# A change to a kernel

A Trainium2 kernel in raw Bass. Each change is traced through the code before it is run; then its result is given, and at the end why.

## The inputs

The reference program's inputs, by name, type and shape:

~~~text
x: float32 [8, 256, 128]
ctx_1024: float32 [8, 64, 128]
L0_attn_W_Q: float32 [16, 64, 128]
L0_attn_W_K: float32 [16, 64, 128]
L0_attn_W_V: float32 [16, 64, 128]
L0_attn_W_O: float32 [16, 128, 64]
L0_xattn_Wq: float32 [128, 128]
L0_xattn_bq: float32 [128]
L0_xattn_Wk: float32 [128, 128]
L0_xattn_bk: float32 [128]
L0_xattn_Wv: float32 [128, 128]
L0_xattn_bv: float32 [128]
L0_xattn_Wo: float32 [128, 128]
L0_xattn_bo: float32 [128]
L0_ffn_router_w: float32 [128, 14]
L0_ffn_rms_w: float32 [14, 128]
L0_ffn_w1: float32 [14, 128, 256]
L0_ffn_w2: float32 [14, 256, 128]
L0_ffn_rms_w_s: float32 [2, 128]
L0_ffn_w1_s: float32 [2, 128, 256]
L0_ffn_w2_s: float32 [2, 256, 128]
L1_attn_W_q: float32 [512, 128]
L1_attn_W_k: float32 [512, 128]
L1_attn_W_v: float32 [128, 128]
L1_attn_W_alpha_w: float32 [512, 128]
L1_attn_W_alpha_b: float32 [512]
L1_attn_W_o: float32 [128, 128]
L1_xattn_Wq: float32 [128, 128]
L1_ffn_router_w: float32 [64, 128]
L1_ffn_e_bias: float32 [64]
L1_ffn_Wg: float32 [64, 128, 64]
L1_ffn_Wu: float32 [64, 128, 64]
L1_ffn_Wd: float32 [64, 64, 128]
L1_ffn_SWg: float32 [128, 128]
L1_ffn_SWu: float32 [128, 128]
L1_ffn_SWd: float32 [128, 128]
~~~

## The kernel

This version passes the check below. Parts that the changes do not touch are left out, as marked.

~~~python
import math
from contextlib import ExitStack
import numpy as np
import concourse.bass as bass
from concourse import mybir
from concourse.alu_op_type import AluOpType as ALU
ACT = mybir.ActivationFunctionType
AX = mybir.AxisListType
F32 = mybir.dt.float32
F32R = mybir.dt.float32r
I32 = mybir.dt.int32
U32 = mybir.dt.uint32
# ... lines 13 to 18 left out
NC_ = N // CH
# ... lines 20 to 30 left out
LN_EPS, RMS_EPS, EPS = 1e-5, 1.1920929e-07, 1e-8
BIG = 1e30
def decoder_program(nc, a, out):
# ... lines 34 to 82 left out
    def sem(name):
        name = COUNTS_ON[name][0] if name in COUNTS_ON else name
        if name not in sems:
            sems[name] = ctx.enter_context(nc.semaphore(name))
        return sems[name]
# ... lines 88 to 91 left out
    with ctx:
# ... lines 93 to 106 left out
        mv = sb("mv", [128, T, 2])
        rs = sb("rs", [128, T])
        nm = sb("nm", [128, T])
        nb = sb("nb", [128, T])
        rs2 = sb("rs2", [128, T])
        ms = sb("ms", [128, T])
        neghalf = sb("neghalf", [128, T])
# ... lines 114 to 301 left out
        FHH = sb("FHH", [128, 4, CH], F32R, sf)
        FHL = sb("FHL", [128, 4, CH], F32R, sf)
        OT1 = U4[:, :, :].rearrange("p a c -> p (a c)")
        GW = [GI1[:, :, :].rearrange("p t d -> p (t d)").bitcast(F32), sb("GW", [128, N], F32, sf)]
        sf.close()
        NEG = -3e38
        SLOT_TOK, SLOT_GATE = bank(7)[:, 256:256 + NT], bank(7)[:, 384:384 + NT]
        RANK, TOTAL = bank(6)[:, 0:E0R * T], bank(6)[:, 256:256 + E0R * T]
        EARLY = ((0, 1, 2, 3), (4, 5), (6, 7), ())
        F_STEPS, F_RECIP, F_GROUPS = 40, 2, 23
        SP_GROUPS = ((0, 8), (8, 12), (12, 16))
        decay = nc.dram_tensor("decay", (H1 * B, S), F32, kind="Internal").ap()
        coef = nc.dram_tensor("coef", (E1, N), F32, kind="Internal").ap()
        w12f = nc.dram_tensor("w12f", (E0, 128, 2 * HID), F32, kind="Internal").ap()
        xrows = nc.dram_tensor("xrows", (N, 128), F32, kind="Internal").ap()
        yrows = nc.dram_tensor("yrows", (NT * 128, 128), F32, kind="Internal").ap()
        w3s = nc.dram_tensor("w3s", (E1 // 2, 128, 768), F32, kind="Internal").ap()
        block = ctx.enter_context(nc.Block())
        def piece(q):
            r, h = q // 2, q % 2
            return (h * 128, 128) if r == 0 else (256 + h * 256, 256)
        def scores(par, q):
            r, h = q // 2, q % 2
            c = (2 * par + r) * CH + h * (128 if r == 0 else 256)
            return PS[:, c:c + (128 if r == 0 else 256)]
        PTP = bank(4, CH, 2).rearrange("p (a c) -> p a c", a=2)[:, :, 0:384]
        UB, OB = bank(6), bank(7)
        def fold_bank(n):
            return bank(4 + n % 4)
        def bias(n, w):
            return brow[:, n * 128:n * 128 + 128].rearrange("p (o d) -> p o d", o=1).to_broadcast([128, w, 128])
        def cols(start, n):
            return slice(start, start + n) if isinstance(start, int) else ds(start, n)
        def sum_bank(t):
            return bank(4 + t // 4)[:, t % 4 * 128:t % 4 * 128 + 128]
        GATES_EXP = 9
        RANKS_AT, HOT_AT = 0, (5, 6, 8, 9)
# ... lines 339 to 362 stand in the diff
        def ln_transpose(pe, n, c, src=None, ready=None):
            for t in tiles(c):
                pe.wait_ge(sem(ready or "ln_x"), t + 1 if ready else T * n + t + 1)
                last = pe.transpose(ln_bank(n, c)[:, t % 4 * 128:t % 4 * 128 + 128], (src or X)[:, t, :], ident[:, :])
            last.then_inc(sem("ln_T"), 1)
        def ln_bank(n, c):
            return bank(c % 2 if n == 2 else c)
        def ln_hi(act, n, c):
            act.wait_ge(sem("ln_T"), NC_ * n + c + 1)
            act.activation(XTh[:, c * CH:c * CH + CH], ln_bank(n, c), ACT.Copy).then_inc(sem("ln_hi"), 1)
        def ln_lo(dve, n, c):
            dve.wait_ge(sem("ln_hi"), NC_ * n + c + 1)
            dve.tensor_tensor(XTl[:, c * CH:c * CH + CH], ln_bank(n, c), XTh[:, c * CH:c * CH + CH].bitcast(F32),
                              ALU.subtract).then_inc(sem("ln_lo"), 1)
        HALF = H1 // 2 * S
        def half(x, h):
            return x[:, h * HALF:h * HALF + HALF]
        def later(x, h):
            return half(x, h).rearrange("p (h t) -> p h t", t=S)[:, :, 1:]
        def state_input(h):
            return bank(4 + 2 * h, CH, 2)
        FW = PS[:, 0:HALF]
        def y_bank(b):
            return bank(2 + b % 2, S)
        slot_xT, slot_h, slot_hT, slot_y = bank(4, 128), bank(5, HID), bank(6, HID), bank(7, 128)
        def in_turn(first, second, behind):
            for c in range(NC_ + behind):
                if c < NC_:
                    first(c)
                if c >= behind:
                    second(c - behind)
        @block.sync
        def _(sp):
            for n in "vo":
                sp.dma_start(w64[n][:, :, :], a["w64" + n]).then_inc(sem("w_vo_in"), 16)
            sp.dma_start(ctxT[:, :], a["ctxT"]).then_inc(sem("ctx_in"), 16)
            sp.dma_start(wx[:, :, :], a["wx"]).then_inc(sem("ctx_in"), 16)
# ... lines 400 to 406 left out
            for name, dst in (("wd", wd_in), ("abias", abias), ("wo1", wo1), ("wqe", wqe), ("wr1", wr1_in),
                              ("ebias", ebias), ("wsh", wsh)):
                sp.dma_start(dst[tuple([slice(None)] * len(dst.shape))], a[name]).then_inc(sem("l1_in"), 16)
# ... lines 410 to 459 left out
            def gates_in(j, s, half):
                for e in range(2):
                    cc = slice(half * 2 * CH, half * 2 * CH + 2 * CH)
                    sp.dma_start(GW[s][64 * e:64 * e + 64, cc],
                                 coef[cols(j * 2 + e, 1), cc].to_broadcast([64, 2 * CH])).then_inc(sem(f"gates_in{s}{half}"), 16)
# ... lines 465 to 492 left out
        def _(pool):
# ... lines 494 to 497 left out
            pool.memset(neghalf[:, :], -0.5).then_inc(sem("consts"), 1)
# ... lines 499 to 514 left out
            pool.wait_ge(sem("ctx_dve"), CTX_DVE["ck_done"])
            pool.tensor_tensor(csq[:, :, :], ck[:, :, :], ck[:, :, :], ALU.mult).then_inc(sem("ctx_pool"), 1)
            pool.wait_ge(sem("ctx_dve"), CTX_DVE["kn_sum"])
            pool.tensor_tensor(kn[:, :], kn[:, :], neghalf[:, 0:B], ALU.pow).then_inc(sem("ctx_pool"), 1)
            def divide(g, k):
                slot, par = (k - 1) % 4, (k - 1) % 2
                pool.wait_ge(sem("rl_done"), g + 1)
                for r, w in ((0, 128), (1, 256)):
                    v = P[:, slot, 256 * r:256 * r + 2 * w].rearrange("p (h c) -> p h c", h=2)
                    f = rl[:, par, 2 * r:2 * r + 2].rearrange("p (h o) -> p h o", o=1).to_broadcast([128, 2, w])
                    last = pool.tensor_tensor(v, v, f, ALU.mult)
                last.then_inc(sem("norm_done"), 1)
            def split(i, m, raw, w):
                pool.wait_ge(sem(f"split_out{m % 2}"), i * SPLITS // 2 * 16 + m // 2 * 16)
                pool.tensor_tensor(WS[m % 2][:, 0:w], raw, ones[:, 0:1].to_broadcast([128, w]), ALU.mult).then_inc(sem("w_rounded"), 1)
            def split_rest(i, m, raw, w):
                pool.wait_ge(sem("w_rounded"), i * SPLITS + m + 1)
                pool.tensor_tensor(WS[m % 2][:, w:2 * w], raw, WS[m % 2][:, 0:w].bitcast(F32), ALU.subtract).then_inc(sem("split_done"), 1)
            def split_step(i, k):
                q, r = k // 4, k % 4
                m = 3 * q + min(r, 2)
                if r < 3:
                    pool.wait_ge(sem(f"raw_in{m % 2}"), i * SPLITS // 2 * 16 + m // 2 * 16 + 16)
                raw = WR[m % 2][:, 0:384]
                if r < 2:
                    split(i, m, raw, 384)
                    split_rest(i, m, raw, 384)
                elif r == 2:
                    pool.wait_ge(sem(f"split_out{m % 2}"), i * SPLITS // 2 * 16 + m // 2 * 16)
                    pool.tensor_tensor(WS[m % 2][:, 0:HID].bitcast(F32), WR[m % 2][:, 0:HID],
                                       rw[:, cols(i * 4 + q, 1)].to_broadcast([128, HID]), ALU.mult).then_inc(sem("w_rounded"), 1)
                else:
                    pool.tensor_copy(WS[m % 2][:, HID:2 * HID].bitcast(F32), WR[m % 2][:, HID:]).then_inc(sem("split_done"), 1)
            pool.wait_ge(sem("rw_in"), 16)
            pool.memset(scratch[:, 11:12], 0.0).then_inc(sem("split_done"), 2)
            with pool.Fori(0, B // 2) as i:
                for k in range(STEPS):
                    divide(i * STEPS + k, k)
                    split_step(i, k)
            divide(B * PAIRS, 0)
            for c in range(NC_):
                ln_factors(pool, 0, c)
            for s in range(2):
                pool.wait_ge(sem(f"split_out{s}"), B // 2 * SPLITS // 2 * 16)
            pool.wait_ge(sem("acc_free"), B + 2)
            pool.iota(iota128[:, :], [[1, 128]], base=0, channel_multiplier=0, allow_small_or_imprecise_dtypes=True).then_inc(sem("route_consts"), 1)
            pool.iota(iotaJ[:, :], [[1, NT]], base=0, channel_multiplier=0, allow_small_or_imprecise_dtypes=True).then_inc(sem("route_consts"), 1)
            pool.iota(iotaK[:, :], [[128, T]], base=0, channel_multiplier=0, allow_small_or_imprecise_dtypes=True).then_inc(sem("route_consts"), 1)
            pool.iota(tokid[:, :], [[128, T]], base=0, channel_multiplier=1, allow_small_or_imprecise_dtypes=True).then_inc(sem("route_consts"), 1)
            pool.memset(notfirst[:, :, :], 1.0).then_inc(sem("route_init"), 1)
            pool.memset(below[:, :], -1.0).then_inc(sem("route_init"), 1)
            pool.memset(G20[:, :, :], NEG).then_inc(sem("route_consts"), 1)
            pool.memset(RPL[:, :, :], NEG).then_inc(sem("route_consts"), 1)
            pool.wait_ge(sem("route_init"), on("route_init", 2))
            pool.memset(notfirst[:, :, 0:1], 0.0).then_inc(sem("route_consts"), 1)
            pool.affine_select(out=below[:, :], in_=below[:, :], compare_op=ALU.is_ge, fill=0.0,
                               base=0, pattern=[[-1, 128]], channel_multiplier=1).then_inc(sem("route_consts"), 1)
            for c in range(NC_):
                cc = slice(c * CH, c * CH + CH)
                pool.wait_ge(sem("q_elu"), 2 * c + 2)
                pool.tensor_tensor(SQ[:, cc], Q[:, cc], Q[:, cc], ALU.mult).then_inc(sem("q_sq"), 1)
            for c in range(NC_):
                cc = slice(4 * c, 4 * c + 4)
                ln_factors(pool, 1, c)
                pool.tensor_tensor(ms[:, cc], mv[:, cc, 1], rs[:, cc], ALU.mult).then_inc(sem("rms"), 1)
                pool.wait_ge(sem("rms"), 4 * c + 1)
                pool.tensor_tensor(ms[:, cc], ms[:, cc], rs[:, cc], ALU.mult).then_inc(sem("rms"), 1)
                pool.wait_ge(sem("rms"), 4 * c + 2)
                pool.tensor_scalar(ms[:, cc], ms[:, cc], RMS_EPS, None, ALU.add).then_inc(sem("rms"), 1)
                pool.wait_ge(sem("rms"), 4 * c + 3)
                pool.tensor_tensor(rs2[:, cc], ms[:, cc], neghalf[:, cc], ALU.pow).then_inc(sem("rms"), 1)
            pool.wait_ge(sem("tok_done"), on("tok_done", 1))
            pool.wait_ge(sem("xs_out"), on("xs_out", 16 * NC_))
            for j in range(NT):
                if j >= RING:
                    pool.wait_ge(sem("xt_ready"), on("xt_ready", j - RING + 1))
                pool.indirect_dma_start(out=XG[j % RING][:, :], out_offset=None, in_=xrows,
                                        in_offset=bass.IndirectOffsetOnAxis(ap=tok[:, j:j + 1], axis=0)).then_inc(sem(f"xg_in{j % RING}"), 16)
            def rows_back(s, c):
                for t in tiles(c):
                    pool.indirect_dma_start(out=X[:, t, :], out_offset=None, in_=yrows, compute_op=ALU.add,
                                            in_offset=bass.IndirectOffsetOnAxis(ap=pidx[:, s, t:t + 1], axis=0)).then_inc(sem(f"y{'ab'[s]}_in{c}"), 16)
            pool.wait_ge(sem("pidx_done"), on("pidx_done", 1))
            pool.wait_ge(sem("shared_added"), on("shared_added", NC_))
            for r in range(RING):
                pool.wait_ge(sem(f"ys_out{r}"), on(f"ys_out{r}", (NT - r + RING - 1) // RING * 16))
            for c in range(NC_):
                rows_back(0, c)
                if c:
                    ln_factors(pool, 2, c - 1)
                pool.wait_ge(sem(f"ya_in{c}"), on(f"ya_in{c}", 64))
                rows_back(1, c)
            ln_factors(pool, 2, NC_ - 1)
            for t in range(T):
                pool.wait_ge(sem("z_ln"), t + 1)
                pool.wait_ge(sem("z_pos"), t + 1)
                pool.tensor_tensor(ZR[:, t, :], ZR[:, t, :], ZA[:, t, :], ALU.add).then_inc(sem("z_sp"), 1)
            pool.memset(mb[:, 0:1], -BIG).then_inc(sem("d_init"), 1)
            pool.memset(db[:, 0:1], 0.0).then_inc(sem("d_init"), 1)
            pool.wait_ge(sem("ab_placed"), 4)
            pool.wait_ge(sem("ab_T"), 1)
            pool.wait_ge(sem("vp_done"), 2 * NC_)
            for k in range(2):
                pool.memset(gb[k][:, :].rearrange("p (h t) -> p h t", h=H1)[:, :, 0:1], 0.0).then_inc(sem("signed_done"), 1)
            for g in range(B):
                if g in (5, 7):
                    ln_factors(pool, 3, (g - 5) // 2)
                d, f, r0 = dfb[g % 2], gb[g % 2], r0b[g % 2]
                for h in range(2):
                    pool.wait_ge(sem("sgn_done"), 2 * g + h + 1)
                    pool.wait_ge(sem("abs_done"), 2 * g + h + 1)
                    pool.tensor_tensor(later(f, h), later(f, h), later(d, h), ALU.mult).then_inc(sem("signed_done"), 1)
                for h in range(2):
                    pool.wait_ge(sem("signed_done"), 2 * g + h + 3)
                    pool.tensor_tensor(later(f, h), later(f, h), later(r0, h), ALU.add).then_inc(sem("floor_done"), 1)
            for c in (2, 3):
                ln_factors(pool, 3, c)
            for h in range(2):
                tt = slice(8 * h, 8 * h + 8)
                pool.wait_ge(sem("es_step"), 11 + h)
                pool.tensor_tensor(SE[:, tt, :], SE[:, tt, :], el[:, tt].rearrange("p (t o) -> p t o", o=1).to_broadcast([128, 8, SC]),
                                   ALU.mult).then_inc(sem("e_prob"), 1)
            for c in range(NC_):
                ln_factors(pool, 4, c)
            pool.wait_ge(sem("x_added"), NC_ + NC_)
            pool.memset(zero[:, :], 0.0).then_inc(sem("f_init"), 1)
            pool.memset(GS[:, :, :], NEG).then_inc(sem("f_init"), 1)
            pool.memset(FR[:, :, :], NEG).then_inc(sem("f_init"), 1)
            pool.memset(scratch[:, 21:22], 0.0).then_inc(sem("fh_done"), 1)
            pool.memset(scratch[:, 22:23], 0.0).then_inc(sem("fhh_done"), 1)
            pool.memset(scratch[:, 23:24], 0.0).then_inc(sem("fhl_done"), 2)
            pool.memset(scratch[:, 1:2], 0.0).then_inc(sem("fg_done"), 2)
            pool.memset(scratch[:, 2:3], 0.0).then_inc(sem("ft_done"), 2)
            pool.memset(scratch[:, 3:4], 0.0).then_inc(sem("fdown_done"), 10)
            pool.wait_ge(sem("f_init"), 3)
            def early_product(k):
                pool.wait_ge(sem("fg_done"), k + 3)
                pool.wait_ge(sem("ft_done"), k + 3)
                pool.tensor_tensor(SG8[:, k, :], SG8[:, k, :], U4[:, k % 4, :], ALU.mult).then_inc(sem("f_early"), 1)
            for s in range(2):
                pool.tensor_copy(fsel[s][:, :, :], sel2[:, s * 2:s * 2 + 2].rearrange("p (e o) -> p e o", o=1)
                                 .to_broadcast([128, 2, 64])).then_inc(sem("f_sel"), 1)
            halves = (slice(0, 8), slice(8, 16))
            for h, tt in enumerate(halves):
                pool.wait_ge(sem("f_step"), F_RECIP * (h + 1))
                pool.tensor_tensor(SF[:, tt, :], SCo[:, tt, :], ebias[:, :].rearrange("p (o e) -> p o e", o=1)
                                   .to_broadcast([128, 8, E1]), ALU.add).then_inc(sem("f_pool"), 1)
            def shared_rest(c):
                pool.wait_ge(sem("sh_hh"), on("sh_hh", c + 1))
                if c >= 2:
                    pool.wait_ge(sem("sh_down"), on("sh_down", c - 1))
                pool.tensor_tensor(FHL[:, c % 2, :], FH[:, c % 2, :], FHH[:, c % 2, :].bitcast(F32), ALU.subtract).then_inc(sem("sh_hl"), 1)
            early_product(0)
            early_product(1)
            shared_rest(0)
            early_product(2)
            early_product(3)
            shared_rest(1)
            for h, tt in enumerate(halves):
                pool.wait_ge(sem("f_step"), F_GROUPS + h)
                g8 = lambda x: x[:, tt, :].rearrange("p t (g e) -> p (t g) e", e=8)
                pool.tensor_tensor(g8(FM), g8(SF), gm[:, tt, :].rearrange("p t (g o) -> p (t g) o", o=1)
                                   .to_broadcast([128, 64, 8]), ALU.mult).then_inc(sem("f_mask"), 1)
                pool.wait_ge(sem("f_mask"), h + 1)
                pool.tensor_tensor(FM[:, tt, :], FM[:, tt, :], zero[:, 0:1].rearrange("p (t o) -> p t o", o=1)
                                   .to_broadcast([128, 8, E1]), ALU.add).then_inc(sem("f_pool"), 1)
            early_product(4)
            early_product(5)
            shared_rest(2)
            early_product(6)
            early_product(7)
            shared_rest(3)
            for h, tt in enumerate(halves):
                pool.wait_ge(sem("f_hi"), h + 1)
                pool.tensor_tensor(GI1[:, tt, 64:128], FM[:, tt, :], GI1[:, tt, 0:64].bitcast(F32), ALU.subtract).then_inc(sem("gates_split"), 1)
            for c in range(NC_):
                ln_factors(pool, 5, c)
        @block.scalar
        def _(act):
            def fold_high(n):
                act.wait_ge(sem("fold"), n + 1)
                dst = (NVh if n < 4 else Mh)[:, n % 4 * CH:n % 4 * CH + CH]
                act.activation(dst, fold_bank(n), ACT.Copy, scale=1.0 if n < 4 else -1.0 / math.sqrt(DH)).then_inc(sem("fold_hi"), 1)
            for n in range(4):
                fold_high(n)
            act.wait_ge(sem("ctx_dve"), CTX_DVE["ck_biased"])
            act.activation(ce[:, :, :], ck[:, :, :], ACT.Exp).then_inc(sem("ctx_act"), 1)
            act.activation(wqh[:, :], wx[:, 3, :], ACT.Copy).then_inc(sem("ctx_act"), 1)
            for n in range(4, 8):
                fold_high(n)
            def split_x(b, slot):
                act.activation(xh[slot][:, :], xall[:, ds(b * S, S)] if not isinstance(b, int) else xall[:, b * S:b * S + S],
                               ACT.Copy).then_inc(sem("xh_done"), 1)
            act.wait_ge(sem("xT_in"), 16)
            act.wait_ge(sem("consts"), 8)
            split_x(0, 0)
            act.wait_ge(sem("ctx_pool"), CTX_POOL["kn_done"])
            act.wait_ge(sem("ctx_pe"), CTX_PE["g2_ready"])
            for b in range(B):
                src = bank(2 + b % 2)[:, b // 2 * 128:b // 2 * 128 + 128]
                act.activation(G2[:, b, :], src, ACT.Copy, scale=kn[:, b:b + 1]).then_inc(sem("ctx_act"), 1)
            def exps(g, k):
                par, slot = (k - 1) % 2, (k - 1) % 4
                for q in range(4):
                    c, w = piece(q)
                    act.wait_ge(sem("masked"), g * 4 + q + 1)
                    last = act.activation(P[:, slot, c:c + w], P[:, slot, c:c + w], ACT.Exp, scale=-1.0,
                                          bias=mn[:, par, q:q + 1], accum_out=ls[:, par, q:q + 1])
                last.then_inc(sem("exp_done"), 1)
            with act.Fori(0, B // 2) as i:
                for k in range(STEPS):
                    g = i * STEPS + k
                    act.wait_ge(sem("u_ready"), g + 1)
                    act.activation(Uh[:, :], UB, ACT.Copy).then_inc(sem("u_hi"), 1)
                    exps(g, k)
                    act.wait_ge(sem("vo_ready"), g + 1)
                    t, q4 = k % 2, k % 8 // 2
                    act.activation(VO[:, t, 4 * q4:4 * q4 + 4, :], UB, ACT.Copy).then_inc(sem("vo_done"), 1)
                    if k in (4, 12):
                        split_x(i * 2 + (1 if k == 4 else 2), 1 if k == 4 else 0)
            exps(B * PAIRS, 0)
            in_turn(lambda c: ln_norm(act, 0, c), lambda c: ln_hi(act, 0, c), 1)
            for c in range(NC_):
                act.wait_ge(sem("q_pe"), c + 1)
                act.activation(EQ[:, c * CH:c * CH + CH], bank(4 + c), ACT.Exp, bias=bq[:, 0:1]).then_inc(sem("q_act"), 1)
            for c in range(NC_):
                act.wait_ge(sem("q_pe"), NC_ + c + 1)
                act.activation(RQ[:, c * CH:c * CH + CH], bank(c), ACT.Ln, scale=float(DX)).then_inc(sem("q_act"), 1)
            for c in range(NC_):
                act.wait_ge(sem("q_act"), NC_ + c + 1)
                act.activation(RQ[:, c * CH:c * CH + CH], RQ[:, c * CH:c * CH + CH], ACT.Exp, scale=-0.5).then_inc(sem("q_act"), 1)
            def norm_and_scale(c):
                ln_norm(act, 1, c)
                act.wait_ge(sem("rms"), 4 * c + 4)
                for t in tiles(c):
                    act.wait_ge(sem("ln_x"), T + t + 1)
                    act.activation(XS[:, t, :], X[:, t, :], ACT.Copy, scale=rs2[:, t:t + 1]).then_inc(sem("xs_done"), 1)
            def scaled_T(c):
                act.wait_ge(sem("ln_T"), NC_ + c + 1)
                act.activation(XTs[:, c * CH:c * CH + CH], bank(c), ACT.Copy).then_inc(sem("ln_hi"), 1)
            in_turn(norm_and_scale, scaled_T, 1)
            for n in range(16):
                act.wait_ge(sem("up_ready"), n + 1)
                if n >= 4:
                    act.wait_ge(sem("down_done"), n - 3)
                act.activation(Hf[:, n % 4, :], bank(4 + n % 2), ACT.Silu).then_inc(sem("sg_done"), 1)
                if n == GATES_EXP:
                    act.wait_ge(sem("lg_sub"), 1)
                    act.activation(Lg[:, :, :], Lg[:, :, :], ACT.Exp).then_inc(sem("lg_exp"), 1)
            act.wait_ge(sem("gslot_done"), on("gslot_done", 1))
            def slot_silu(j):
                act.wait_ge(sem("hs_ready"), on("hs_ready", j + 1))
                if j >= 2:
                    act.wait_ge(sem("ht_ready"), on("ht_ready", j - 1))
                act.activation(hS[j % 2][:, :], slot_h, ACT.Silu).then_inc(sem("hs_done"), 1)
            def slot_out(j):
                act.wait_ge(sem("yt_ready"), on("yt_ready", j + 1))
                if j >= RING:
                    act.wait_ge(sem(f"ys_out{j % RING}"), on(f"ys_out{j % RING}", j // RING * 16))
                act.activation(Y[j % RING][:, :], slot_y, ACT.Copy, scale=gslot[:, j:j + 1]).then_inc(sem("yt_done"), 1)
            for i in range(NT + 3):
                if i < NC_:
                    act.wait_ge(sem("down_done"), 16)
                    act.activation(OT[:, i * CH:i * CH + CH], bank(i), ACT.Copy).then_inc(sem("sums_out"), 1)
                if 1 <= i < NT + 1:
                    slot_silu(i - 1)
                if i >= 3:
                    slot_out(i - 3)
            def query_and_decay(t):
                act.wait_ge(sem("dq_ready"), t + 1)
                if t >= 2:
                    act.wait_ge(sem("pr_done"), t - 1)
                act.activation(QS[:, t % 2, :], bank(4 + t % 2), ACT.Copy).then_inc(sem("qs_done"), 1)
                act.wait_ge(sem("dz_ready"), t + 1)
# ... lines 789 to 910 left out
        def _(dve):
# ... lines 912 to 916 left out
            def fold_rest(n):
                dve.wait_ge(sem("fold_hi"), n + 1)
                cols = slice(n % 4 * CH, n % 4 * CH + CH)
# ... lines 920 to 1004 left out
            for c in range(NC_):
                cc = slice(c * CH, c * CH + CH)
                dve.wait_ge(sem("q_act"), c + 1)
                dve.tensor_scalar(EQ[:, cc], EQ[:, cc], 1.0, -1.0, ALU.min, ALU.add).then_inc(sem("q_elu"), 1)
                dve.wait_ge(sem("q_elu"), 2 * c + 1)
                dve.scalar_tensor_tensor(Q[:, cc], bank(4 + c), bq[:, 0:1], EQ[:, cc], ALU.add, ALU.max).then_inc(sem("q_elu"), 1)
            dve.memset(tiny[:, :], 1e-37)
            dve.memset(abr[:, :].bitcast(F32), 0.0).then_inc(sem("wr1"), 1)
            dve.memset(onesr[:, :].bitcast(F32), 1.0).then_inc(sem("l1_split"), 1)
            dve.wait_ge(sem("l1_in"), 16 * 7)
            dve.memset(wr1h[:, :].bitcast(F32), 0.0).then_inc(sem("wr1"), 1)
            dve.memset(wr1l[:, :].bitcast(F32), 0.0).then_inc(sem("wr1"), 1)
            dve.wait_ge(sem("wr1"), 3)
            dve.tensor_copy(wr1h[:, 0:E1], wr1_in[:, :]).then_inc(sem("wr1"), 1)
            dve.tensor_copy(wdh[:, :], wd_in[:, :]).then_inc(sem("wr1"), 1)
            dve.tensor_copy(wshh[:, :], wsh[:, :]).then_inc(sem("wr1"), 1)
            dve.tensor_copy(abr[0:1, :], abias[:, :]).then_inc(sem("wr1"), 1)
            dve.wait_ge(sem("wr1"), 7)
            dve.tensor_tensor(abr[32:33, :], abias[:, :], abr[0:1, :].bitcast(F32), ALU.subtract).then_inc(sem("l1_split"), 1)
            dve.tensor_tensor(wr1l[:, 0:E1], wr1_in[:, :], wr1h[:, 0:E1].bitcast(F32), ALU.subtract).then_inc(sem("l1_split"), 1)
            dve.tensor_tensor(wdl[:, :], wd_in[:, :], wdh[:, :].bitcast(F32), ALU.subtract).then_inc(sem("l1_split"), 1)
            dve.tensor_scalar(wo1e[:, :], wo1[:, :], EPS / 2, None, ALU.mult)
            dve.tensor_tensor(wshl[:, :], wsh[:, :], wshh[:, :].bitcast(F32), ALU.subtract).then_inc(sem("l1_split"), 1)
            for c in range(NC_):
                cc = slice(c * CH, c * CH + CH)
                dve.wait_ge(sem("q_sq"), c + 1)
                dve.wait_ge(sem("q_act"), 2 * NC_ + c + 1)
                dve.tensor_tensor(Q[:, cc], Q[:, cc], RQ[:, cc], ALU.mult).then_inc(sem("q_done"), 1)
            for c in range(NC_):
                dve.wait_ge(sem("ln_T"), c + 1)
                dve.tensor_tensor(X[:, 4 * c:4 * c + 4, :], X[:, 4 * c:4 * c + 4, :], bias(2, 4), ALU.add).then_inc(sem("bo_added"), 1)
            def add_bank(c, b):
                x = Xp[:, S + c * CH:S + c * CH + CH]
                dve.tensor_tensor(x, x, bank(b), ALU.add).then_inc(sem("x_added"), 1)
            def add_query_out(c):
                dve.wait_ge(sem("q_pe"), 2 * NC_ + c + 1)
                dve.wait_ge(sem("bo_added"), c + 1)
                add_bank(c, 4 + c)
                dve.wait_ge(sem("x_added"), c + 1)
                ln_stats(dve, 1, c)
            for c in range(NC_):
                add_query_out(c)
            steps = [0]
            def after_last():
                dve.wait_ge(sem("g_step"), steps[0])
            def done(instruction):
                instruction.then_inc(sem("g_step"), 1)
                steps[0] += 1
            by_tile = lambda x: x.rearrange("p e t -> p t e")
            bt = lambda v, w: v.rearrange("p (t o) -> p t o", o=1).to_broadcast([128, T, w])
            be = lambda v: v.rearrange("p (e o) -> p e o", o=1).to_broadcast([128, E0R, T])
            def choose(c):
                cc = slice(4 * c, 4 * c + 4)
                dve.wait_ge(sem("logits_T"), c + 1)
                done(dve.tensor_copy(G20[:, cc, 0:E0R], bank(4 + c, 4 * E0R).rearrange("p (t e) -> p t e", e=E0R)))
                after_last()
                for t in tiles(c):
                    last = dve.max(M8[:, t, :], G20[:, t, :])
                done(last)
                after_last()
                done(dve.tensor_copy(RPL[:, cc, 0:2], M8[:, cc, 0:2]))
                after_last()
                for t in tiles(c):
                    last = dve.match_replace(RP[:, t, :], RPL[:, t, :], G20[:, t, :], -NEG)
                done(last)
                after_last()
                dve.tensor_scalar(by_tile(chosen[:, :, cc]), RP[:, cc, 0:E0R], 2.9e38, None, ALU.is_ge).then_inc(sem("chosen_done"), 1)
            dve.wait_ge(sem("route_consts"), on("route_consts", 8))
            for c in range(NC_):
                choose(c)
            flat2 = lambda x: x.rearrange("p e t -> p (e t)")
            dve.wait_ge(sem("rank_ready"), on("rank_ready", 1))
            done(dve.tensor_tensor_scan(flat2(upto[:, :, :]), flat2(notfirst[:, :, :]), TOTAL, 0.0, ALU.mult, ALU.add))
            after_last()
            done(dve.tensor_tensor(over[:, :, :], upto[:, :, T - 1:T].to_broadcast([128, E0R, T]),
                                   iotaK[:, :].rearrange("p (o t) -> p o t", o=1).to_broadcast([128, E0R, T]), ALU.is_gt))
            dve.tensor_tensor(flat2(pos[:, :, :]), RANK, flat2(upto[:, :, :]), ALU.add).then_inc(sem("pos_step"), 1)
            after_last()
            done(dve.tensor_reduce(ntile[:, :], over[:, :, :], AX.X, ALU.add))
            after_last()
# ... lines 1085 to 1109 left out
            for s in range(2):
# ... lines 1111 to 1114 left out
                for h in range(2):
                    tt = slice(8 * h, 8 * h + 8)
# ... lines 1117 to 1124 left out
            def gates_step(n):
                if n == 0:
                    dve.reciprocal(lm[:, :], rs2[:, :]).then_inc(sem("lm_done"), 1)
# ... lines 1128 to 1199 left out
            def signed_values(c):
                cc = slice(c * CH, c * CH + CH)
                dve.wait_ge(sem("dv_ready"), c + 1)
                dve.tensor_scalar(VS[:, cc], bank(c % 2), 0.0, 2 * EPS, ALU.is_ge, ALU.mult).then_inc(sem("vp_done"), 1)
                dve.wait_ge(sem("vp_done"), 2 * c + 1)
                dve.scalar_tensor_tensor(VP[:, cc], bank(c % 2), EPS, VS[:, cc], ALU.subtract, ALU.add).then_inc(sem("vp_done"), 1)
# ... lines 1206 to 1252 left out
            dve.wait_ge(sem("r_step"), 8)
            dve.tensor_copy(WUr[0:64, :, :], wu[:, :, :]).then_inc(sem("r_step"), 1)
            dve.wait_ge(sem("r_step"), 9)
            dve.tensor_tensor(WUr[64:128, :, :], wu[:, :, :], WUr[0:64, :, :].bitcast(F32), ALU.subtract).then_inc(sem("wu_done"), 1)
            def state_scan(g):
                for h in range(2):
                    dve.wait_ge(sem("u_bc"), 2 * g + h + 1)
                    v = VP[:, g * S:g * S + S].rearrange("p (o t) -> p o t", o=1).to_broadcast([128, 4, S])
                    q = state_input(h).rearrange("p (h t) -> p h t", h=4)
                    dve.tensor_tensor(q, q, v, ALU.mult).then_inc(sem("qr_done"), 1)
            def first_scan(g):
                if g >= 2:
                    dve.wait_ge(sem("y0_done"), g - 1)
                    dve.wait_ge(sem("floor_done"), 2 * g - 2)
                if g:
                    dve.wait_ge(sem(f"decay_in{g % 2}"), (g + 1) // 2 * 16)
                for h in range(2):
                    dve.wait_ge(sem("qr_done"), 2 * g + h + 1)
                    if g == 0:
                        dve.wait_ge(sem("w0_out"), on("w0_out", h + 1))
                    dve.tensor_tensor_scan(half(r0b[g % 2], h), half(Wb[g % 2], h), state_input(h), 0.0,
                                           ALU.mult, ALU.add).then_inc(sem("scan1_done"), 1)
            def state_diff(g, h):
                dve.wait_ge(sem("scan1_done"), 2 * g + h + 1)
                dve.scalar_tensor_tensor(half(dfb[g % 2], h), state_input(h), -2.0, half(r0b[g % 2], h),
                                         ALU.mult, ALU.add).then_inc(sem("diff_done"), 1)
            def floor_scan(g, h):
                if g >= 2:
                    dve.wait_ge(sem("y1_done"), g - 1)
                dve.wait_ge(sem("floor_done"), 2 * g + h + 1)
                dve.wait_ge(sem("w_bc"), 2 * g + h + 3)
                dve.tensor_tensor_scan(half(rb[g % 2], h), FW, half(gb[g % 2], h), 0.0,
                                       ALU.mult, ALU.add).then_inc(sem("scan2_done"), 1)
            def state_stats(b):
                dve.wait_ge(sem("y_out"), b + 1)
                for t in (2 * b, 2 * b + 1):
                    dve.bn_stats(st[:, t, :], X[:, t, :]).then_inc(sem("ln_st"), 1)
                for t in (2 * b, 2 * b + 1):
# ... lines 1291 to 1297 stand in the diff
                if g >= 3:
                    state_stats(g - 3)
                for h in range(2):
                    state_diff(g, h)
                    if g:
                        floor_scan(g - 1, h)
            for h in range(2):
                floor_scan(B - 1, h)
            for b in (B - 3, B - 2, B - 1):
                state_stats(b)
            def masked_scores(h):
                sc_ = bank(4 + h).rearrange("p (b r s) -> p b r s", b=B // 2, r=2)
                sev = SE[:, 8 * h:8 * h + 8, :].rearrange("p (b r) s -> p b r s", r=2)
                dve.wait_ge(sem("es_ready"), 2 * h + 2)
                dve.tensor_tensor(sev[:, :, 0, :], sc_[:, :, 0, :], cmask[:, 128:192].rearrange("p (o s) -> p o s", o=1)
                                  .to_broadcast([128, B // 2, SC]), ALU.subtract).then_inc(sem("es_step"), 1)
                dve.tensor_copy(sev[:, :, 1, :], sc_[:, :, 1, :]).then_inc(sem("es_step"), 1)
            def row_reduce(h, after, op):
                tt = slice(8 * h, 8 * h + 8)
                dve.wait_ge(sem("es_step"), after)
                dve.tensor_reduce(em[:, tt], SE[:, tt, :], AX.X, op).then_inc(sem("es_step"), 1)
            def less_maximum(h, after):
                tt = slice(8 * h, 8 * h + 8)
                dve.wait_ge(sem("es_step"), after)
                dve.tensor_tensor(SE[:, tt, :], SE[:, tt, :], em[:, tt].rearrange("p (t o) -> p t o", o=1).to_broadcast([128, 8, SC]),
                                  ALU.subtract).then_inc(sem("es_step"), 1)
            masked_scores(0)
            row_reduce(0, 2, ALU.max)
            masked_scores(1)
            less_maximum(0, 3)
            row_reduce(1, 5, ALU.max)
            less_maximum(1, 7)
            for h in range(2):
                dve.wait_ge(sem("e_act"), h + 1)
                row_reduce(h, 8, ALU.add)
            for h in range(2):
                dve.wait_ge(sem("es_step"), 9 + h)
# ... lines 1335 to 1345 left out
            def step(ops, pool_steps=0):
                for h in range(2):
# ... lines 1348 to 1351 left out
                    tt = slice(8 * h, 8 * h + 8)
# ... lines 1353 to 1369 left out
            for h in range(2):
                tt = slice(8 * h, 8 * h + 8)
# ... lines 1372 to 1432 left out
        def _(pe):
# ... lines 1434 to 1437 left out
            def fold(n):
# ... lines 1439 to 1442 left out
                for h in range(4):
                    for m in range(2):
                        rows, p = slice(m * 64, m * 64 + 64), n % 4 // 2 * 4 + h
# ... lines 1446 to 1466 left out
            for b in range(B):
                r = slice(b % 2 * 64, b % 2 * 64 + 64)
# ... lines 1469 to 1477 left out
            def project_u(g, k):
                b, p = k // PAIRS, k % PAIRS
                for h in range(2):
                    w = slice((2 * p + h) * 128, (2 * p + h) * 128 + 128)
# ... lines 1482 to 1491 left out
            def weighted_sums(g, k, turn=None):
                p, par = (k - 3) % PAIRS, (k - 3) % 2
                pe.wait_ge(sem("pt_done"), g + 1)
                if p == 0:
                    pe.wait_ge(sem("acc_free"), turn * 2 + k // PAIRS + 2)
# ... lines 1497 to 1531 left out
            def project_query(c):
                cc = slice(c * CH, c * CH + CH)
                pe.wait_ge(sem("ln_lo"), c + 1)
                mm3(bank(4 + c), (wqh[:, :], wql[:, :]), (XTh[:, cc], XTl[:, cc])).then_inc(sem("q_pe"), 1)
# ... lines 1536 to 1649 left out
            for t in range(T):
                p, tok_cols = t % 2, slice(t * 128, t * 128 + 128)
                pe.wait_ge(sem("ln_lo"), NC_ + t // 4 + 1)
                for n, b0, what, free in ((0, 4, "dq_ready", "qs_done"), (2, 6, "dz_ready", "z_pos"), (1, 2, "dk_ready", "pr_done")):
                    if t >= 2:
                        pe.wait_ge(sem(free), t - 1)
                    w = slice(n * CH, n * CH + CH)
# ... lines 1657 to 1663 left out
                if t % 4 == 3:
                    c = t // 4
                    cc = slice(c * CH, c * CH + CH)
                    w = slice(3 * CH, 3 * CH + 128)
                    mm3(bank(c % 2), (wdh[:, w], wdl[:, w]), (XTh[:, cc], XTl[:, cc])).then_inc(sem("dv_ready"), 1)
# ... lines 1669 to 1769 left out
            def router_logits(c):
                cc = slice(c * CH, c * CH + CH)
                pe.wait_ge(sem("ln_lo"), 2 * NC_ + c + 1)
                mm3(bank(4 + c), (wr1h[:, :], wr1l[:, :]), (XTh[:, cc], XTl[:, cc])).then_inc(sem("router_T"), 1)
# ... lines 1774 to 1802 left out
            for c in range(NC_):
                cc = slice(c * CH, c * CH + CH)
                if c:
                    pe.wait_ge(sem("sh_sg"), on("sh_sg", c))
                mm3(bank(6), (wshh[:, 0:128], wshl[:, 0:128]), (XTh[:, cc], XTl[:, cc])).then_inc(sem("sh_g"), 1)
                if c:
                    pe.wait_ge(sem("sh_h"), on("sh_h", c))
                mm3(bank(7), (wshh[:, 128:256], wshl[:, 128:256]), (XTh[:, cc], XTl[:, cc])).then_inc(sem("sh_u"), 1)
# ... lines 1811 to 1907 left out
~~~

## The check

Each version is built for the chip and then run in the instruction-level simulator with its race detector on. The run must end, and the outputs must be finite and agree with the reference within bounds. A version can fail by a data race, a semaphore race, a deadlock, NaN or inf, wrong values, a read of memory that it has not written, or a refusal by the build. The simulator fills memory that was never written with NaN and refuses most reads of bytes that still belong to an earlier tile.

## Change 1, to the kernel above

~~~diff
--- before.py
+++ after.py
@@ -339,24 +339,28 @@
         STEPS = 2 * PAIRS
         def tiles(c):
             return range(4 * c, 4 * c + 4)
+        def turn(n, c):
+            return NC_ * n + c
         def ln_stats(dve, n, c, src=None):
             for t in tiles(c):
                 dve.bn_stats(st[:, t, :], src(t) if src else X[:, t, :]).then_inc(sem("ln_st"), 1)
             for t in tiles(c):
                 dve.wait_ge(sem("ln_st"), T * n + t + 1)
                 last = dve.bn_aggr(mv[:, t, :], st[:, t, :])
-            last.then_inc(sem("ln_mv"), 1)
+            last.then_inc(sem("ln_ag"), 1)
+            ln_shift(dve, turn(n, c), slice(4 * c, 4 * c + 4))
+        def ln_shift(dve, k, cc):
+            dve.wait_ge(sem("ln_ag"), k + 1)
+            dve.tensor_scalar(ms[:, cc], mv[:, cc, 1], LN_EPS, None, ALU.add)
+            dve.tensor_scalar(nm[:, cc], mv[:, cc, 0], -1.0, None, ALU.mult).then_inc(sem("ln_mv"), 1)
         def ln_factors(pool, n, c):
-            cc, k = slice(4 * c, 4 * c + 4), NC_ * n + c
+            cc, k = slice(4 * c, 4 * c + 4), turn(n, c)
             pool.wait_ge(sem("ln_mv"), k + 1)
-            pool.tensor_scalar(ms[:, cc], mv[:, cc, 1], LN_EPS, None, ALU.add).then_inc(sem("ln_factor"), 1)
-            pool.tensor_scalar(nm[:, cc], mv[:, cc, 0], -1.0, None, ALU.mult).then_inc(sem("ln_factor"), 1)
-            pool.wait_ge(sem("ln_factor"), 4 * k + 2)
             pool.tensor_tensor(rs[:, cc], ms[:, cc], neghalf[:, cc], ALU.pow).then_inc(sem("ln_factor"), 1)
-            pool.wait_ge(sem("ln_factor"), 4 * k + 3)
+            pool.wait_ge(sem("ln_factor"), 2 * k + 1)
             pool.tensor_tensor(nb[:, cc], nm[:, cc], rs[:, cc], ALU.mult).then_inc(sem("ln_factor"), 1)
         def ln_norm(act, n, c, src=None):
-            act.wait_ge(sem("ln_factor"), 4 * (NC_ * n + c) + 4)
+            act.wait_ge(sem("ln_factor"), 2 * turn(n, c) + 2)
             for t in tiles(c):
                 act.activation(X[:, t, :], src(t) if src else X[:, t, :], ACT.Identity, scale=rs[:, t:t + 1],
                                bias=nb[:, t:t + 1]).then_inc(sem("ln_x"), 1)
@@ -1291,7 +1295,8 @@
                     dve.wait_ge(sem("ln_st"), 3 * T + t + 1)
                     last = dve.bn_aggr(mv[:, t, :], st[:, t, :])
                 if b % 2:
-                    last.then_inc(sem("ln_mv"), 1)
+                    last.then_inc(sem("ln_ag"), 1)
+                    ln_shift(dve, turn(3, b // 2), slice(2 * b - 2, 2 * b + 2))
             for g in range(B):
                 state_scan(g)
                 first_scan(g)
~~~

### Trace

1. Hunks in order.
   - `turn(n, c)` is new and returns `NC_ * n + c`.
   - `ln_stats` moves its increment from `ln_mv` to a new semaphore `ln_ag`, then calls `ln_shift`.
   - `ln_shift` puts two Vector instructions after the aggregates. They read `mv[:, cc, 1]` and `mv[:, cc, 0]` and write `ms[:, cc]` and `nm[:, cc]`. The second increments `ln_mv`.
   - `ln_factors` loses two Pool instructions and one wait. `ln_factor` now rises by 2 per turn, and the inner wait becomes `2 * k + 1`.
   - `ln_norm` waits for `2 * turn(n, c) + 2`.
   - The inline statistics in the state loop increment `ln_ag` on odd `b` and call `ln_shift` with turn `turn(3, b // 2)` and tiles `2b-2` to `2b+1`.

2. Counts on `ln_factor`. With T = 16 and four tiles per chunk, `NC_` is 4.
   - Turn k = 0: the pow makes the value 1, Pool waits for 1, and the product `nb` makes it 2. `ln_norm(0, 0)` waits for 2.
   - Turn k = 9 (n = 2, c = 1): 18 increments precede it. The pow gives 19 = 2*9+1, `nb` gives 20, and `ln_norm` waits for 2*9+2 = 20.
   - Last turn, k = 23 (n = 5, c = 3): the pow gives 47 and `nb` gives 48, against a wait for 48.
   - Pool calls run in the order n = 0, 1, 2, 3, 4, 5. For n = 3 they are c = 0, 1 at g = 5, 7 and then `for c in (2, 3)`, so the turns are monotonic. All printed increments come from Pool.

3. Counts on `ln_ag` and `ln_mv`. Each turn gives one `ln_ag`, from the last `bn_aggr`. `ln_shift` waits for k+1, then one `ln_mv` follows. Turn 4 is `add_query_out(0)`: `ln_ag` is 4 before it and 5 after, against a wait for 5. The wait is on the engine's own earlier instruction, so it cannot form a cycle with another engine.

4. State loop. Does the slice match the turn? b = 1 gives `turn(3, 0)` = 12 and tiles 0 to 3. b = 3 gives 13 and tiles 4 to 7. b = 7 gives 15 and tiles 12 to 15. On even b nothing increments, and those `bn_aggr` writes precede the odd ones on the same queue. At b = 1 the wait is for 13 after 12 earlier turns plus this one. Pool at g = 5 waits for `ln_mv` at 13; `state_stats(1)` runs in Vector's trip g = 4. Pool at g = 7 waits for 14, from `state_stats(3)` at Vector's trip g = 6. The new instructions wait on nothing from Pool, so no circular dependency is added.

5. Same-engine reads after writes. The Trainium skill's VectorE page says the DRAIN does not make a same-engine read after a write safe, and that a semaphore removes the stale read. Is `mv` fenced before both new reads? `dve.wait_ge(sem("ln_ag"), k + 1)` stands before both. It follows the last of four aggregates. The queue is strict FIFO, one in-order pipeline, and the earlier aggregates are ahead of that last one.

6. The `ms` instruction has no increment of its own; only `nm` signals `ln_mv`. Can Pool's pow read `ms` too early? Both are short streams of four elements on the same in-order Vector pipeline, `ms` first. The DRAIN gap between them separates their starts, and completion of the second comes after the first has passed the same pipe. The printed code signals groups the same way for Pool, with `last` covering four `bn_aggr` writes. The pair neither reads nor overwrites the other's output.

7. Pool after the removal. The lost wait `4 * k + 2` ordered Pool's own writes of `ms` and `nm` before the pow and `nb`. Those writers are now on Vector, and `pool.wait_ge(sem("ln_mv"), k + 1)` covers both. The read of `rs` in `nb` is covered by `2 * k + 1`, reached only by this turn's pow.

8. The rms chain for n = 1 writes `ms` on Pool: `ms = mv * rs`, then two updates, then the pow into `rs2`. Is there a clash with Vector's write of `ms` in the same turn? Vector's write for turn 4+c is over before `ln_mv` rises. Vector's later turns of n = 1 touch other columns. Pool's pow on `ms` is finished before `nb` begins, by the wait in step 7, so the first rms write cannot pass that read. `rs` is likewise complete.

9. When does Vector next overwrite those `ms` columns? That is n = 2. The statistics need X after `rows_back`. Pool issues those gathers only after `xs_out`; XS in turn comes from `norm_and_scale`, which waits for `rms` at 4c+4, the end of the chain. The printed lines thus put Pool's last use of `ms` before the DMA that changes X. The call of `ln_stats` for n = 2 is left out, so its own wait on the gathers is not seen, but the old `mv` and X accesses needed that same wait.

10. Overwrite of `ms` and `nm` between n = 0 and n = 1. Pool reads `nm` for `nb`, whose increment releases `ln_norm`. `ln_x` then releases the transposes, and `ln_T` at c+1 is awaited by Vector before `bo_added`. `add_query_out(c)` follows. The chain closes chunk by chunk, so the new Vector write lands after Pool's reads.

11. The same question for n = 2 to 3, 3 to 4 and 4 to 5. Each new round takes statistics of values that were produced from the previous normalised X, and that X was released through `ln_factor` at `2k+2`. Pool's reads of `ms` and `nm` precede that value. For `mv` the hazard shrinks: Pool reads it now only in the rms chain, already ordered in steps 8 and 9.

12. Legality and values. `tensor_scalar` on Vector with fp32 SBUF input of step 2 and an immediate is an ordinary form; the 1x mode takes any stride. Start partitions are all 0 and no new operand is in PSUM. `mv + 1e-5` and `mv * -1` are the same fp32 operations as before. No SBUF is added, because `ms` and `nm` existed.

13. One semaphore is added. The chip has 256 per core, and `COUNTS_ON` merges some names, so room may be limited. The full list is in lines left out, and the total cannot be formed. Any further inline use of `ln_mv` or `ln_factor` in those lines is also unseen.

14. Weighing. The counters agree at first, middle and last turns. The riskiest new access is Vector's write of `ms` against Pool's rms use of the same buffer. It closes with `act.wait_ge(sem("rms"), 4 * c + 4)` and the chain to the gathers. No printed line leads to a fault; the remaining risk is the semaphore total. The version is expected to pass.

Verdict before the run: it passes the check (chance of passing: 88 in 100).

### Result

The version passed the check. It also gave the right result on a Trainium2 chip.

## Why change 1 passed

A near version produced NaN or inf:

~~~text
NonfiniteError: dt.float32@PS_set+2048:[[4096, 128], [1, 512]]_acted has 2 nonfinite elements, 0.0030517578125%
~~~

From that version to this one (the hunks that bear on the fault; 8 others are left out):

~~~diff
--- before.py
+++ after.py
@@ -348,13 +348,18 @@
                 dve.wait_ge(sem("ln_st"), T * n + t + 1)
                 last = dve.bn_aggr(mv[:, t, :], st[:, t, :])
-            last.then_inc(sem("ln_mv"), 1)
-            ln_factors(dve, turn(n, c), slice(4 * c, 4 * c + 4))
-        def ln_factors(dve, k, cc):
-            dve.wait_ge(sem("ln_mv"), k + 1)
-            dve.scalar_tensor_tensor(rs[:, cc], mv[:, cc, 1], LN_EPS, neghalf[:, cc], ALU.add, ALU.max).then_inc(sem("ln_rs"), 1)
-            dve.wait_ge(sem("ln_rs"), k + 1)
-            dve.scalar_tensor_tensor(nb[:, cc], mv[:, cc, 0], -1.0, rs[:, cc], ALU.mult, ALU.mult).then_inc(sem("ln_factor"), 1)
+            last.then_inc(sem("ln_ag"), 1)
+            ln_shift(dve, turn(n, c), slice(4 * c, 4 * c + 4))
+        def ln_shift(dve, k, cc):
+            dve.wait_ge(sem("ln_ag"), k + 1)
+            dve.tensor_scalar(ms[:, cc], mv[:, cc, 1], LN_EPS, None, ALU.add)
+            dve.tensor_scalar(nm[:, cc], mv[:, cc, 0], -1.0, None, ALU.mult).then_inc(sem("ln_mv"), 1)
+        def ln_factors(pool, n, c):
+            cc, k = slice(4 * c, 4 * c + 4), turn(n, c)
+            pool.wait_ge(sem("ln_mv"), k + 1)
+            pool.tensor_tensor(rs[:, cc], ms[:, cc], neghalf[:, cc], ALU.pow).then_inc(sem("ln_factor"), 1)
+            pool.wait_ge(sem("ln_factor"), 2 * k + 1)
+            pool.tensor_tensor(nb[:, cc], nm[:, cc], rs[:, cc], ALU.mult).then_inc(sem("ln_factor"), 1)
         def ln_norm(act, n, c, src=None):
-            act.wait_ge(sem("ln_factor"), turn(n, c) + 1)
+            act.wait_ge(sem("ln_factor"), 2 * turn(n, c) + 2)
             for t in tiles(c):
                 act.activation(X[:, t, :], src(t) if src else X[:, t, :], ACT.Identity, scale=rs[:, t:t + 1],
@@ -571,4 +578,14 @@
                 pool.wait_ge(sem("q_elu"), 2 * c + 2)
                 pool.tensor_tensor(SQ[:, cc], Q[:, cc], Q[:, cc], ALU.mult).then_inc(sem("q_sq"), 1)
+            for c in range(NC_):
+                cc = slice(4 * c, 4 * c + 4)
+                ln_factors(pool, 1, c)
+                pool.tensor_tensor(ms[:, cc], mv[:, cc, 1], rs[:, cc], ALU.mult).then_inc(sem("rms"), 1)
+                pool.wait_ge(sem("rms"), 4 * c + 1)
+                pool.tensor_tensor(ms[:, cc], ms[:, cc], rs[:, cc], ALU.mult).then_inc(sem("rms"), 1)
+                pool.wait_ge(sem("rms"), 4 * c + 2)
+                pool.tensor_scalar(ms[:, cc], ms[:, cc], RMS_EPS, None, ALU.add).then_inc(sem("rms"), 1)
+                pool.wait_ge(sem("rms"), 4 * c + 3)
+                pool.tensor_tensor(rs2[:, cc], ms[:, cc], neghalf[:, cc], ALU.pow).then_inc(sem("rms"), 1)
             pool.wait_ge(sem("tok_done"), on("tok_done", 1))
             pool.wait_ge(sem("xs_out"), on("xs_out", 16 * NC_))
@@ -1019,10 +1047,4 @@
                 dve.wait_ge(sem("x_added"), c + 1)
                 ln_stats(dve, 1, c)
-                cc = slice(4 * c, 4 * c + 4)
-                dve.tensor_tensor(ms[:, cc], mv[:, cc, 1], rs[:, cc], ALU.mult).then_inc(sem("rms"), 1)
-                dve.wait_ge(sem("rms"), 3 * c + 1)
-                dve.tensor_tensor(ms[:, cc], ms[:, cc], rs[:, cc], ALU.mult).then_inc(sem("rms"), 1)
-                dve.wait_ge(sem("rms"), 3 * c + 2)
-                dve.scalar_tensor_tensor(rs2[:, cc], ms[:, cc], RMS_EPS, neghalf[:, cc], ALU.add, ALU.max).then_inc(sem("rms"), 1)
             for c in range(NC_):
                 add_query_out(c)
~~~

The move is sound because only the simple arithmetic goes to Vector: `LN_EPS` is added into `ms` and the mean negated into `nm`. The inverse root stays in Pool's `ALU.pow` with `neghalf`, which `pool.memset(neghalf[:, :], -0.5)` fills.

The near version had no power in these normalisation factors. Its `scalar_tensor_tensor(... LN_EPS, neghalf[:, cc], ALU.add, ALU.max)` gives max(variance + 1e-5, -0.5). For any variance of zero or more, that is variance + 1e-5, so `rs` was not an inverse standard deviation. `rs2` had the same `ALU.max`.

The message reports 2 nonfinite elements of 128 * 512 = 65536 in an activation of a `PS` region. If its offset 2048 counts elements, as the step 4096 seems to, the region is bank 4. The likely first victim is then `act.activation(EQ[...], bank(4 + c), ACT.Exp, ...)` at c = 0, overflowing on badly scaled input. The message does not name the instruction. This rule comes from the code's arithmetic.

The order is the other risk. `ms` has no increment of its own; `nm`, behind it on Vector's in-order queue, raises `ln_mv`, and Pool waits for k + 1. `ln_ag` fences `mv` before both reads, as the Trainium skill's VectorE page requires.

The trace in hindsight. The forecast was right. Steps 2 and 12 carry it: the counts (2k + 1, 2k + 2, last 48) recount correctly, and the pow is kept with the same add and multiply around it. Steps 5 to 7 close the ordering.

Step 9 overreaches in "The printed lines thus put Pool's last use of `ms` before the DMA": the increments of `xs_out`, which should link `xs_done` to the gathers, are not printed. Steps 9 and 11 therefore rest partly on left-out lines, as do the calls for n = 2, 4 and 5.

The result settles step 13's doubt, since the added semaphore fits, and the simulator's race detector found nothing on the buffers of steps 6 to 11. The chip run gave the right result once built this way. The trace named no second fault.

To carry over. When a normalisation factor is split between two engines, check that the inverse square root is still computed (here by a power with exponent -0.5), and that the consumer's wait follows the last producer of every input it reads.
